# A change to a kernel

A Trainium2 kernel in raw Bass. Each change is traced through the code before it is run; then its result is given, and at the end why.

## The inputs

From the reference program:

~~~python
kernel_name = 'mk_conv_seq_d1_conv_nchw256_22ac59'
~~~

The reference program's inputs, by name, type and shape:

~~~text
x: float32 [8, 256, 56, 56]
L0_conv_xq_w: float32 [512, 128]
L0_conv_xq_b: float32 [512]
L0_conv_xk_w: float32 [512, 128]
L0_conv_xk_b: float32 [512]
L0_conv_xv_w: float32 [512, 128]
L0_conv_xv_b: float32 [512]
L0_conv_xp_w: float32 [128, 512]
L0_conv_xp_b: float32 [128]
L0_conv_rel_x: float32 [4, 3136]
L0_conv_yq_w: float32 [512, 128]
L0_conv_yq_b: float32 [512]
L0_conv_yk_w: float32 [512, 128]
L0_conv_yk_b: float32 [512]
L0_conv_yv_w: float32 [512, 128]
L0_conv_yv_b: float32 [512]
L0_conv_yp_w: float32 [128, 512]
L0_conv_yp_b: float32 [128]
L0_conv_rel_y: float32 [4, 3136]
L0_conv_cp_w: float32 [256, 256]
L0_conv_cp_b: float32 [256]
L0_conv_m1_w: float32 [512, 256]
L0_conv_m1_b: float32 [512]
L0_conv_m2_w: float32 [256, 512]
L0_conv_m2_b: float32 [256]
L0_conv_ls1: float32 [256, 1, 1]
L0_conv_ls2: float32 [256, 1, 1]
~~~

## The kernel

This version passes the check below. Parts that the changes do not touch are left out, as marked.

~~~python
from contextlib import ExitStack
import concourse.bass as bass
from concourse import mybir
F32 = mybir.dt.float32
F32R = mybir.dt.float32r
ALU = mybir.AluOpType
ACT = mybir.ActivationFunctionType
AX_X = mybir.AxisListType.X
P = 128
B, DIM, L = 8, 256, 56
HW = L * L
NH = 4
# ... lines 13 to 15 left out
T = DIM // P
FT = 2 * DIM // P
SEQ = 4
BLK = 2 * SEQ * L
STEPS_IMG = L // (2 * SEQ)
STEPS = B * STEPS_IMG
LAST = STEPS - STEPS_IMG
LQ = L // NH
PAD = 64
QW = 2 * SEQ * L
NCOL = 30
C_QB, C_VB, C_PB, C_CPB, C_M1B, C_M2B, C_LS1, C_LS2 = 0, 8, 16, 18, 20, 24, 26, 28
def axial_block_kernel(nc, x, wq, wk, wv, wpT, cpT, m1T, m2T, columns, ls_rows, rel_tiled, out):
    ctx = ExitStack()
    with ctx:
        def sb(name, shape, dt=F32):
            return ctx.enter_context(nc.sbuf_tensor(name, shape, dt))
# ... lines 33 to 40 left out
        u_hi = sb("u_hi", [P, T, NH, P], F32R)
        u_lo = sb("u_lo", [P, T, NH, P], F32R)
        u_bias = sb("u_bias", [P, T, NH])
        o_w = sb("o_w", [P, T, NH, NH, P])
        o_bias = sb("o_bias", [P, T, NH])
# ... lines 46 to 53 left out
        y_image = sb("y_image", [P, 2 * HW])
        x_raw = sb("x_raw", [P, BLK])
        x_hi = sb("x_hi", [P, T, BLK], F32R)
        x_lo = sb("x_lo", [P, T, BLK], F32R)
        x_pad = sb("x_pad", [P, T, 2 * SEQ, PAD])
        u = sb("u", [P, T, 2 * SEQ, NH, PAD])
# ... lines 60 to 62 left out
        expd = sb("expd", [P, QW])
        row_max = sb("row_max", [P, 8])
        row_sum = sb("row_sum", [P, 8])
        row_rec = sb("row_rec", [P, 8])
# ... lines 67 to 85 stand in the diff
        st_cp = ax[:, 0:T * DIM].rearrange("p (t o) -> p t o", t=T)
        st_m1 = ax[:, T * DIM:3 * T * DIM].rearrange("p (t o) -> p t o", t=T)
        st_m2 = hid[:, :, 0:DIM]
        ps_score = bank("ps_score")
        ps_pt = bank("ps_pt")
        ps_z = [bank("ps_z0"), bank("ps_z1")]
        ps_un = [bank("ps_un0"), bank("ps_un1")]
        ps_mlp = [bank("ps_mlp0"), bank("ps_mlp1")]
        ps_o = [ps_un[1], ps_score, ps_pt, ps_z[0]]
# ... lines 95 to 105 left out
        stored = sem("stored")
# ... lines 107 to 112 left out
        pt_done = sem("pt_done")
# ... lines 114 to 121 left out
        inverted = sem("inverted")
        prob_made = sem("prob_made")
        z_done = sem("z_done")
        z0_out = sem("z0_out")
        z1_out = sem("z1_out")
        u_done = sem("u_done")
        u_out = sem("u_out")
        o_done = sem("o_done")
        o_out = sem("o_out")
        cpin_x_made = sem("cpin_x_made")
        cpin_y_made = sem("cpin_y_made")
        cpinhi_made = sem("cpinhi_made")
# ... lines 134 to 136 left out
        net_made = sem("net_made")
        nethi_made = sem("nethi_made")
# ... lines 139 to 142 left out
        hidlo_a_made = sem("hidlo_a_made")
        hidlo_b_made = sem("hidlo_b_made")
        m2_done = sem("m2_done")
        out_made = sem("out_made")
        x_v = x
        out_v = out
        def chunk_of(ap, c, t0, nt):
            src = ap[bass.ds(c // STEPS_IMG, 1), t0 * P:(t0 + nt) * P, bass.ds((c % STEPS_IMG) * BLK, BLK)]
            return src.rearrange("b (t p) n -> p (b t) n", p=P)
# ... lines 152 to 157 left out
        def _(sp):
# ... lines 159 to 163 left out
            sp.dma_start(st_m2, m2T.rearrange("(t p) o -> p t o", p=P)).then_inc(weights_in, 16)
            for q in range(STEPS_IMG):
                sp.dma_start(y_image[:, q * BLK:(q + 1) * BLK], chunk_of(x_v, q, 1, 1)[:, 0, :]).then_inc(y_loaded, 16)
            sp.dma_start(x_raw[:, :], chunk_of(x_v, 0, 0, 1)[:, 0, :]).then_inc(x_loaded, 16)
            def load_y(s):
                sp.wait_ge(xpad_made, 2 * s + 2)
                sp.wait_ge(xlo_made, 2 * s + 2)
                n = s + STEPS_IMG
                at = (n // STEPS_IMG) % 2 * HW + n % STEPS_IMG * BLK
                sp.dma_start(y_image[:, bass.ds(at, BLK)], chunk_of(x_v, n, 1, 1)[:, 0, :]).then_inc(y_loaded, 16)
            def load_x(s):
                sp.wait_ge(xpad_made, 2 * s - 1)
                sp.wait_ge(xlo_made, 2 * s - 1)
# ... lines 177 to 218 stand in the diff
            mm = nc.tensor.matmul
            pe.wait_ge(weights_in, 16 * 11)
            pe.wait_ge(rel_in, 16 * (1 + 2 * T * NH + 2))
            for b in range(T):
# ... lines 223 to 225 left out
                for h in range(NH):
                    mm(ps_un[0][:, h * P:(h + 1) * P], st_q[:, b, h], st_k[:, b, h], start=True, stop=True)
                    mm(ps_o[h][:, :], st_v[:, b, h], st_p[:, b].rearrange("p m o -> p (m o)"), start=True, stop=True)
                for h in range(NH):
                    mm(ps_mlp[0][:, h:h + 1], st_k[:, b, h], cols[:, C_QB + b * NH + h:C_QB + b * NH + h + 1],
                       start=True, stop=True)
                for m in range(NH):
                    last = mm(ps_mlp[1][:, 0:NH], st_p[:, b, m], cols[:, C_VB + b * NH:C_VB + (b + 1) * NH],
                              start=(m == 0), stop=(m == NH - 1))
# ... lines 235 to 241 stand in the diff
            pe.wait_ge(ident_made, 2)
            pe.wait_ge(pads_zeroed, 3)
            pe.wait_ge(prep_act, 2)
            pe.wait_ge(prep_dve, 21)
            def three(ps, w_hi, w_lo, a_hi, a_lo, first, last):
                mm(ps, w_lo, a_hi, start=first, stop=False)
                mm(ps, w_hi, a_lo, start=False, stop=False)
                return mm(ps, w_hi, a_hi, start=False, stop=last)
            def values_t(g, k):
                br, kk = k // 2, k % 2
                pe.wait_ge(xpad_made, g // 2 + 1 if isinstance(g, int) else 2 * ((g - k) // 4) + br + 1)
                if not isinstance(g, int) or g:
                    pe.wait_ge(z0_out, g)
                    pe.wait_ge(xtlo_made, g)
                for pair in range(2):
                    last = nc.tensor.transpose(ps_z[0][:, pair * P:(pair + 1) * P],
# ... lines 258 to 260 left out
            def scores(g, blk, k):
                br, kk = k // 2, k % 2
# ... lines 263 to 265 left out
                for pair in range(2):
                    for hp in range(2):
                        for sq in range(2):
                            n = 4 * kk + 2 * pair + sq
                            at = ((pair * 2 + hp) * 2 + sq) * L
                            last = mm(ps_score[:, at:at + L],
# ... lines 272 to 274 left out
            def probs_t(g):
# ... lines 276 to 278 left out
                for n in range(4):
                    last = nc.tensor.transpose(ps_pt[:, n * P:(n + 1) * P],
                                               prob[:, 2 * n:2 * n + 2, :].rearrange("p s j -> p (s j)"),
                                               ident[:, :])
                last.then_inc(pt_done, 1)
            def weigh(g, k, more):
                pe.wait_ge(pthi_made, g + 2)
                pe.wait_ge(ptlo_made, g + 2)
                pe.wait_ge(xthi_made, g + 1)
                pe.wait_ge(xtlo_made, g + 2 if more else g + 1)
                pe.wait_ge(z1_out, g + 1)
                pe.wait_ge(z0_out, g + 1)
                for pair in range(2):
                    for sq in range(2):
                        rows = slice(PAD * sq, PAD * sq + L)
                        last = three(ps_z[sq][:, pair * NH * L:(pair + 1) * NH * L], xt_hi[rows, k % 2, pair, :],
# ... lines 295 to 317 stand in the diff
                    if first:
                        pe.wait_ge(out_made, 2 * c + 1 + t)
                    else:
                        pe.wait_ge(hid_made, 4 * c - 1 + t)
                for i in range(T):
                    pe.wait_ge(cpinhi_made, 2 * c + 3 + i)
                    pe.wait_ge((cpinlo_x_made, cpinlo_y_made)[i], c + 1)
                    for t in range(T):
                        last = three(ps_mlp[t][:, 0:BLK], cp_hi[:, i, t * P:(t + 1) * P],
                                     cp_lo[:, i, t * P:(t + 1) * P], cpin_hi[:, i, :], cpin_lo[:, i, :],
                                     i == 0, i == T - 1)
                        if i == T - 1:
                            last.then_inc(cp_done, 1)
            def expand(c, t, first=True):
                pe.wait_ge(nethi_made, c + 1)
                pe.wait_ge(netlo_made, c + 1)
                if t >= 2:
                    pe.wait_ge(hid_made, 4 * c + t - 1)
                elif first:
                    pe.wait_ge(net_made, 2 * c + 1 + t)
                else:
                    pe.wait_ge(out_made, 2 * c + 1 + t)
                for i in range(T):
                    last = three(ps_mlp[t % 2][:, 0:BLK], m1_hi[:, i, t * P:(t + 1) * P],
                                 m1_lo[:, i, t * P:(t + 1) * P], net_hi[:, i, :], net_lo[:, i, :],
                                 i == 0, i == T - 1)
                last.then_inc(m1_done, 1)
            def contract(c, first=True):
                for t in range(T):
                    if first:
                        pe.wait_ge(hid_made, 4 * c + 3 + t)
                    else:
                        pe.wait_ge(net_made, 2 * c + 3 + t)
                    for i in range(FT):
                        if t == 0 and i % 2 == 0:
                            pe.wait_ge(hidhi_made, 2 * c + 3 + i // 2)
                            pe.wait_ge(hidlo_a_made if i == 0 else hidlo_b_made, c + 2)
                        last = three(ps_mlp[t][:, 0:BLK], m2_hi[:, i, t * P:(t + 1) * P],
# ... lines 356 to 371 stand in the diff
                    more = not (last and k == 3)
                    if more:
                        values_t(g + 1, (k + 1) % 4)
# ... lines 375 to 414 stand in the diff
                if more:
                    compress(c + 1, first=False)
                contract(c, first=not more)
            compress(LAST)
            last_image(LAST)
            with pe.Fori(LAST + 1, STEPS - 1) as c:
                last_image(c)
            last_image(STEPS - 1, more=False)
        @block.scalar
        def _(act):
            act.dma_start(cols[:, :], columns).then_inc(rel_in, 16)
            for n in range(2):
                act.dma_start(ls_bc[:, n, :], ls_rows[n:n + 1, :].to_broadcast([P, DIM])).then_inc(rel_in, 16)
            act.wait_ge(rel_zeroed, 1)
            for b in range(T):
                for h in range(NH):
                    w = 2 * L - 1
                    src = rel_tiled[b, h, L - 1:L - 1 + L * (w - 1)].rearrange("(i j) -> i j", j=w - 1)[:, 0:L]
# ... lines 433 to 440 left out
            act.sem_inc(pthi_made, 1)
            act.sem_inc(cpinhi_made, 2)
            act.sem_inc(z1_out, 1)
            def query_out(m, blk, h, br, bk):
                act.wait_ge(u_done, m + 1)
                if not isinstance(m, int) or blk:
                    act.wait_ge(s_done, 2 * blk)
                nc.scalar.activation(u[:, br, :, h, 0:L], ps_un[bk][:, 0:BLK].rearrange("p (s i) -> p s i", i=L),
                                     ACT.Identity, bias=u_bias[:, br, h:h + 1]).then_inc(u_out, 1)
            def exps(g):
                act.wait_ge(shifted, g + 1)
# ... lines 452 to 470 stand in the diff
                    act.wait_ge(z_done, g + 1)
# ... lines 472 to 506 stand in the diff
                    act.wait_ge(hidlo_a_made, c + 1)
                    act.wait_ge(hidlo_b_made, c + 1)
                act.wait_ge(m1_done, 4 * c + t + 5)
                nc.scalar.activation(hid[:, t, :], ps_mlp[t % 2][:, 0:BLK], ACT.Gelu,
                                     bias=cols[:, C_M1B + t:C_M1B + t + 1]).then_inc(hid_made, 1)
            act.wait_ge(prep_dve, 21)
            act.wait_ge(pads_zeroed, 3)
            for m in range(6):
# ... lines 515 to 541 stand in the diff
            nc.vector.memset(x_pad[:, :, :, :], 0.0).then_inc(pads_zeroed, 1)
            nc.vector.memset(u[:, :, :, :, :], 0.0).then_inc(pads_zeroed, 1)
            nc.vector.memset(prob[:, :, :], 0.0).then_inc(pads_zeroed, 1)
# ... lines 545 to 547 left out
            for b in range(T):
# ... lines 549 to 551 left out
                nc.vector.scalar_tensor_tensor(out=u_lo[:, b].rearrange("p h c -> p (h c)"), in0=ps_un[0][:, :],
                                               scalar=SCALE, in1=u_hi[:, b].rearrange("p h c -> p (h c)").bitcast(F32),
                                               op0=ALU.mult, op1=ALU.subtract).then_inc(prep_dve, 1)
# ... lines 555 to 563 left out
            for i in range(FT):
                last = nc.vector.tensor_tensor(st_m2[:, i, :], st_m2[:, i, :], ls_bc[:, 1, :], ALU.mult)
# ... lines 566 to 579 left out
            nc.vector.tensor_tensor(cp_lo[:, :, :], st_cp, cp_hi[:, :, :].bitcast(F32),
                                    ALU.subtract).then_inc(prep_dve, 1)
# ... lines 582 to 588 stand in the diff
            dve.sem_inc(ptlo_made, 1)
            dve.sem_inc(stored, 16)
            def split_hi(blk, s, br):
                if br == 0:
                    dve.wait_ge(x_loaded, 16 * s + 16)
                    src = x_raw[:, :].rearrange("p (s i) -> p s i", i=L)
                else:
                    dve.wait_ge(y_loaded, 16 * STEPS_IMG * (s // STEPS_IMG + 1))
                    src = y_block(y_image, s)
                if not isinstance(blk, int) or blk >= 2:
                    dve.wait_ge(u_done, 4 * blk - 4)
                nc.vector.tensor_scalar(x_hi[:, br, :].rearrange("p (s i) -> p s i", i=L), src, 1.0, None,
                                        ALU.mult).then_inc(xhi_made, 1)
            def pad(blk, s, br):
                src = x_raw[:, :].rearrange("p (s i) -> p s i", i=L) if br == 0 else y_block(y_image, s)
# ... lines 604 to 607 left out
            def softmax_a(g, k):
                br = k // 2
# ... lines 610 to 630 left out
            def values_out(g, k):
                dve.wait_ge(xt_done, g + 1)
                if not isinstance(g, int) or g:
                    dve.wait_ge(z_done, g)
                nc.vector.tensor_copy(xt_hi[:, k % 2].rearrange("p a c -> p (a c)"),
                                      ps_z[0][:, 0:2 * P]).then_inc(xthi_made, 1)
                dve.wait_ge(xthi_made, g + 1)
                nc.vector.tensor_tensor(xt_lo[:, k % 2].rearrange("p a c -> p (a c)"), ps_z[0][:, 0:2 * P],
                                        xt_hi[:, k % 2].rearrange("p a c -> p (a c)").bitcast(F32),
                                        ALU.subtract).then_inc(xtlo_made, 1)
            def probs_lo(g):
                dve.wait_ge(pthi_made, g + 2)
                dve.wait_ge(z_done, g + 1)
                nc.vector.tensor_tensor(pt_lo[:, :, :].rearrange("p a (h m i) -> p (a h) m i", m=NH, i=LQ),
# ... lines 645 to 662 stand in the diff
                    more = not (last and k == 3)
# ... lines 664 to 711 stand in the diff
                    dve.wait_ge(cp_done, 2 * c + t + 3)
                    dve.wait_ge(stored, free)
                    dve.wait_ge(tail_loaded, 16 * c + 16)
                    nc.vector.scalar_tensor_tensor(out=nets[buf][:, t, :], in0=ps_mlp[t][:, 0:BLK],
                                                   scalar=cp_bias[:, t:t + 1], in1=x_tail[:, t, :],
                                                   op0=ALU.add, op1=ALU.add).then_inc(net_made, 1)
            def split_hidden_hi(c, t):
                dve.wait_ge(m2_done, 2 * c + 2)
                dve.wait_ge(hid_made, 4 * c + t + 2)
                nc.vector.tensor_copy(hid_hi[:, t:t + 2, :].rearrange("p t n -> p (t n)"),
                                      hid[:, t:t + 2, :].rearrange("p t n -> p (t n)")).then_inc(hidhi_made, 1)
            def split_hidden_lo(c):
                dve.wait_ge(hidhi_made, 2 * c + 3)
                nc.vector.tensor_tensor(hid_lo[:, 0:2, :].rearrange("p t n -> p (t n)"),
                                        hid[:, 0:2, :].rearrange("p t n -> p (t n)"),
                                        hid_hi[:, 0:2, :].rearrange("p t n -> p (t n)").bitcast(F32),
                                        ALU.subtract).then_inc(hidlo_a_made, 1)
            def add_out(c, buf):
                for t in range(T):
                    dve.wait_ge(m2_done, 2 * c + t + 3)
                    nc.vector.scalar_tensor_tensor(out=nets[buf][:, t, :], in0=ps_mlp[t][:, 0:BLK],
                                                   scalar=m2_bias[:, t:t + 1], in1=nets[buf][:, t, :],
                                                   op0=ALU.add, op1=ALU.add).then_inc(out_made, 1)
            for b in range(T):
                split_hi(b, 0, b)
                pad(b, 0, b)
# ... lines 738 to 768 stand in the diff
            pool.wait_ge(ident_made, 1)
            nc.gpsimd.affine_select(out=ident[:, :], in_=ident[:, :], compare_op=ALU.not_equal, fill=1.0, base=0,
                                    pattern=[[-1, P]], channel_multiplier=1).then_inc(ident_made, 1)
            pool.wait_ge(pads_zeroed, 3)
            def split_lo(blk, s, br):
                pool.wait_ge(xhi_made, blk + 1)
                pool.wait_ge(ident_made, 2)
                src = x_raw[:, :].rearrange("p (s i) -> p s i", i=L) if br == 0 else y_block(y_image, s)
# ... lines 777 to 805 stand in the diff
                pool.wait_ge(hidhi_made, 2 * c + 4)
                nc.gpsimd.tensor_tensor(hid_lo[:, 2:4, :].rearrange("p t n -> p (t n)"),
# ... lines 808 to 850 stand in the diff
    from concourse.bass_utils import run_bass_kernel_spmd
    p = {k.removeprefix("L0_conv_"): np.asarray(v) for k, v in inputs.items()}
# ... lines 853 to 856 left out
    w = 2 * L - 1
# ... lines 858 to 878 left out
~~~

## The check

Each version is built for the chip and then run in the instruction-level simulator with its race detector on. The run must end, and the outputs must be finite and agree with the reference within bounds. A version can fail by a data race, a semaphore race, a deadlock, NaN or inf, wrong values, a read of memory that it has not written, or a refusal by the build. The simulator fills memory that was never written with NaN and refuses most reads of bytes that still belong to an earlier tile.

## Change 1, to the kernel above

~~~diff
--- before.py
+++ after.py
@@ -67,19 +67,21 @@
         prob = sb("prob", [P, 8, PAD])
         pt_hi = sb("pt_hi", [P, 2, NH * L], F32R)
         pt_lo = sb("pt_lo", [P, 2, NH * L], F32R)
-        z = sb("z", [P, NH, NH, 2 * SEQ, LQ])
+        z = sb("z", [P, T, NH, NH, 2 * SEQ, LQ])
         ax = sb("ax", [P, HW])
         ay = sb("ay", [P, 2 * HW])
         x_tail = sb("x_tail", [P, T, BLK])
-        cpin = sb("cpin", [P, T, BLK])
         cpin_hi = sb("cpin_hi", [P, T, BLK], F32R)
         cpin_lo = sb("cpin_lo", [P, T, BLK], F32R)
-        nets = [sb("net0", [P, T, BLK]), sb("net1", [P, T, BLK])]
+        net = sb("net", [P, T, BLK])
         net_hi = sb("net_hi", [P, T, BLK], F32R)
         net_lo = sb("net_lo", [P, T, BLK], F32R)
         hid = sb("hid", [P, FT, BLK])
         hid_hi = sb("hid_hi", [P, FT, BLK], F32R)
         hid_lo = sb("hid_lo", [P, FT, BLK], F32R)
+        y_spare = y_image[:, 0:2 * T * BLK].rearrange("p (a t n) -> p a t n", a=2, t=T)
+        nets = [net[:, :, :], y_spare[:, 0]]
+        cpins = [hid[:, 0:T, :], y_spare[:, 1]]
         stage = ay[:, 0:2 * 4 * NH * P].rearrange("p (b w h c) -> p b w h c", b=2, w=4, h=NH) \
             if 2 * HW >= 2 * 4 * NH * P else None
         st_q, st_k, st_v, st_p = (stage[:, :, w] for w in range(4))
@@ -177,42 +179,43 @@
                 sp.dma_start(x_raw[:, :], chunk_of(x_v, s, 0, 1)[:, 0, :]).then_inc(x_loaded, 16)
             def load_tail(c):
                 sp.dma_start(x_tail[:, :, :], chunk_of(x_v, c, 0, T)).then_inc(tail_loaded, 16)
-            def step(s, y=False, xr=False, tail=False, more=False):
+            def store(c, buf):
+                sp.wait_ge(out_made, 2 * c + 4)
+                sp.dma_start(chunk_of(out_v, c, 0, T), nets[buf]).then_inc(stored, 16)
+            def step(s, y=False, xr=False, tail=False, out=False):
                 c = s - STEPS_IMG
                 if y:
                     load_y(s)
-                if more:
-                    sp.wait_ge(net_made, 2 * c + 2)
-                    load_tail(c + 1)
+                if out:
+                    store(c - 1, 0)
                 if xr:
                     load_x(s + 2)
                 if tail:
-                    sp.wait_ge(out_made, 2 * c + 4)
-                    sp.dma_start(chunk_of(out_v, c, 0, T), nets[0][:, :, :]).then_inc(stored, 16)
+                    sp.wait_ge(net_made, 2 * c + 2)
+                    load_tail(c + 1)
             def last_image(c, buf, more=True):
                 if more:
                     sp.wait_ge(net_made, 2 * c + 4)
                     load_tail(c + 2)
-                sp.wait_ge(out_made, 2 * c + 4)
-                sp.dma_start(chunk_of(out_v, c, 0, T), nets[buf][:, :, :]).then_inc(stored, 16)
+                store(c, buf)
             load_x(1)
             with sp.Fori(0, STEPS_IMG) as s:
                 step(s, y=True, xr=True)
             load_tail(0)
-            with sp.Fori(STEPS_IMG, STEPS - STEPS_IMG) as s:
-                step(s, y=True, xr=True, tail=True, more=True)
+            step(STEPS_IMG, y=True, xr=True, tail=True)
+            with sp.Fori(STEPS_IMG + 1, STEPS - STEPS_IMG) as s:
+                step(s, y=True, xr=True, tail=True, out=True)
             with sp.Fori(STEPS - STEPS_IMG, STEPS - 2) as s:
-                step(s, xr=True, tail=True, more=True)
+                step(s, xr=True, tail=True, out=True)
             for s in range(STEPS - 2, STEPS):
-                step(s, tail=True, more=True)
-            sp.wait_ge(net_made, 2 * LAST + 2)
-            load_tail(LAST + 1)
+                step(s, tail=True, out=True)
+            last_image(LAST - 1, 0)
             with sp.Fori(LAST, STEPS - 3, 2) as c:
-                last_image(c, 0)
-                last_image(c + 1, 1)
-            last_image(STEPS - 3, 0)
-            last_image(STEPS - 2, 1, more=False)
-            last_image(STEPS - 1, 0, more=False)
+                last_image(c, 1)
+                last_image(c + 1, 0)
+            last_image(STEPS - 3, 1)
+            last_image(STEPS - 2, 0, more=False)
+            last_image(STEPS - 1, 1, more=False)
             sp.wait_ge(stored, 16 * (STEPS + 1))
         @block.tensor
         def _(pe):
@@ -235,7 +238,7 @@
                 last.then_inc(prep_mm, 1)
             pe.sem_inc(s_done, 2)
             pe.sem_inc(z_done, 1)
-            pe.sem_inc(o_done, 1)
+            pe.sem_inc(o_done, 3)
             pe.sem_inc(cp_done, 2)
             pe.sem_inc(m1_done, 4)
             pe.sem_inc(m2_done, 2)
@@ -295,23 +298,27 @@
                                      xt_lo[rows, k % 2, pair, :], pt_hi[rows, pair, :], pt_lo[rows, pair, :],
                                      True, True)
                 last.then_inc(z_done, 1)
-            def queries(m, blk, h, bk, free):
-                br = h[1]
+            def queries(blk, br, h, bk, free):
                 pe.wait_ge(xhi_made, blk + 1)
                 pe.wait_ge(xlo_made, blk + 1)
                 if free is not None:
                     pe.wait_ge(*free)
-                three(ps_un[bk][:, 0:BLK], u_hi[:, br, h[0]], u_lo[:, br, h[0]], x_hi[:, br, :], x_lo[:, br, :],
+                three(ps_un[bk][:, 0:BLK], u_hi[:, br, h], u_lo[:, br, h], x_hi[:, br, :], x_lo[:, br, :],
                       True, True).then_inc(u_done, 1)
-            def project(blk, br, g, bk, free):
-                pe.wait_ge(z0_out, g + 2)
-                pe.wait_ge(z1_out, g + 2)
-                pe.wait_ge(*free)
+            def project(g, br, half, bk):
+                pe.wait_ge(z0_out, g + 1)
+                pe.wait_ge(z1_out, g + 1)
+                if isinstance(g, int) and g > 4 * STEPS - 4:
+                    pe.wait_ge(u_out, 2 * NH * STEPS)
+                    pe.wait_ge(o_out, g)
+                else:
+                    pe.wait_ge(u_out, 2 * g + 5)
                 n = BLK // NH
-                for h in range(NH):
+                for h in range(2):
                     for m in range(NH):
-                        last = mm(ps_un[bk][:, h * n:(h + 1) * n], o_w[:, br, h, m],
-                                  z[:, h, m].rearrange("p s i -> p (s i)"), start=(m == 0), stop=(m == NH - 1))
+                        last = mm(ps_un[bk][:, h * n:(h + 1) * n], o_w[:, br, 2 * half + h, m],
+                                  z[:, br, 2 * half + h, m].rearrange("p s i -> p (s i)"),
+                                  start=(m == 0), stop=(m == NH - 1))
                 last.then_inc(o_done, 1)
             def compress(c, first=True):
                 for t in range(T):
@@ -356,16 +363,7 @@
                                      m2_lo[:, i, t * P:(t + 1) * P], hid_hi[:, i, :], hid_lo[:, i, :],
                                      i == 0, i == FT - 1)
                     last.then_inc(m2_done, 1)
-            jobs = [("y", 0), ("u", 0), ("u", 1), ("u", 2), ("u", 3), ("x", 0), ("u", 4), ("u", 5), ("u", 6), ("u", 7)]
-            first_u = {1: 1, 2: 2, 3: 3, 4: 4, 6: 5, 7: 6, 8: 7, 9: 8}
-            def freed(s, n):
-                j = n - 2
-                if j < 0:
-                    return u_out, 8 * s + 6 - (1 if j == -2 else 0)
-                if jobs[j][0] == "u":
-                    return u_out, 8 * s + 6 + first_u[j]
-                return o_out, 2 * s + (2 if jobs[j][0] == "y" else 3)
-            def step(s, tail, first=False, last=False):
+            def step(s, tail=False, out=False, first=False, last=False):
                 c = s - STEPS_IMG
                 for k in range(4):
                     g = 4 * s + k
@@ -375,40 +373,34 @@
                     probs_t(g)
                     if more:
                         scores(g + 1, 2 * s + (k + 1) // 2, (k + 1) % 4)
-                    n = (1, 3, 6, 8)[k]
-                    if k == 0 and not first:
-                        project(2 * s - 1, 1, g - 1, 0, freed(s, 0))
-                    if k == 2:
-                        project(2 * s, 0, g - 1, 1, (u_out, 8 * s + 8) if last else freed(s, 5))
-                    if k % 2 == 0:
-                        weigh(g, k, more)
-                    for hh in range(2):
-                        if not (last and k > 0):
-                            head = 2 * ((k + 3) % 2) + hh
-                            free = freed(s, n + hh)
-                            if first and k == 0:
-                                free = u_out, 6 if hh == 0 else 5
-                            queries(None, 2 * s + (k + 3) // 2, (head, (k + 3) // 2 % 2), (n + hh) % 2, free)
-                    if k % 2:
-                        weigh(g, k, more)
-                    if tail and k == 0:
+                    if not (first and k < 2):
+                        project(g, 0 if k >= 2 else 1, k % 2, k % 2)
+                    weigh(g, k, more)
+                    if not (last and k > 0):
+                        br = (k + 3) // 2 % 2
+                        queries(2 * s + (k + 3) // 2, br, 2 * ((k + 3) % 2), 1 - k % 2, (u_out, 2 * g + 6))
+                        queries(2 * s + (k + 3) // 2, br, 2 * ((k + 3) % 2) + 1, k % 2, (o_out, g + 2))
+                    if out and k == 0:
+                        contract(c - 1)
+                    if tail and k == 1:
                         compress(c)
-                    if tail and k == 1:
-                        for t in range(FT):
-                            expand(c, t)
-                    if tail and k == 3:
-                        contract(c)
+                    if tail and k >= 2:
+                        expand(c, 2 * k - 4)
+                        expand(c, 2 * k - 3)
             for m in range(6):
-                queries(m, m // 4, (m % 4, m // 4), m % 2, (u_out, m - 1) if m >= 2 else None)
+                queries(m // 4, m // 4, m % 4, m % 2, (u_out, m - 1) if m >= 2 else None)
             values_t(0, 0)
             scores(0, 0, 0)
-            step(0, False, first=True)
+            step(0, first=True)
             with pe.Fori(1, STEPS_IMG) as s:
-                step(s, False)
-            with pe.Fori(STEPS_IMG, STEPS - 1) as s:
-                step(s, True)
-            step(STEPS - 1, True, last=True)
-            project(2 * STEPS - 1, 1, 4 * STEPS - 1, 0, (u_out, 8 * STEPS))
+                step(s)
+            step(STEPS_IMG, tail=True)
+            with pe.Fori(STEPS_IMG + 1, STEPS - 1) as s:
+                step(s, tail=True, out=True)
+            step(STEPS - 1, tail=True, out=True, last=True)
+            project(4 * STEPS, 1, 0, 0)
+            project(4 * STEPS + 1, 1, 1, 1)
+            contract(LAST - 1)
             def last_image(c, more=True):
                 for t in range(FT):
                     expand(c, t, first=isinstance(c, int) and c == LAST)
@@ -452,19 +444,16 @@
                 if not isinstance(g, int) or g:
                     act.wait_ge(prob_made, g)
                 nc.scalar.activation(expd[:, :], score[:, :], ACT.Exp).then_inc(exped, 1)
-            def step(s, tail, last=False):
+            def z_out(g, k):
+                act.wait_ge(z_done, g + 2)
+                if k % 2 == 0:
+                    act.wait_ge(o_done, g + 1)
+                for sq, made in ((0, z0_out), (1, z1_out)):
+                    src = ps_z[sq][:, 0:2 * NH * L].rearrange("p (a n i) -> p a n i", a=2, i=LQ)
+                    dst = z[:, k // 2].rearrange("p h m (q a s) i -> p q s a (h m) i", q=2, a=2)[:, k % 2, sq]
+                    nc.scalar.activation(dst, src, ACT.Copy).then_inc(made, 1)
+            def step(s, tail=False, first=False, last=False):
                 c = s - STEPS_IMG
-                def z_out(g, k):
-                    act.wait_ge(z_done, g + 2)
-                    if k % 2 == 0:
-                        act.wait_ge(o_done, 2 * s + k // 2 + 1)
-                    take_z(nc.scalar, 1, k).then_inc(z1_out, 1)
-                def queries_out(k):
-                    n = (1, 3, 6, 8)[k]
-                    for hh in range(2):
-                        if not (last and k > 0):
-                            query_out(8 * s + 2 * k + 6 + hh, 2 * s + (k + 3) // 2, 2 * ((k + 3) % 2) + hh,
-                                      (k + 3) // 2 % 2, (n + hh) % 2)
                 for k in range(4):
                     g = 4 * s + k
                     act.wait_ge(pt_done, g + 1)
@@ -472,35 +461,31 @@
                     nc.scalar.activation(pt_hi[:, :, :].rearrange("p a (h m i) -> p (a h) m i", m=NH, i=LQ),
                                          ps_pt[:, :].rearrange("p (n i m) -> p n m i", i=PAD // NH, m=NH)[:, :, :, 0:LQ],
                                          ACT.Copy).then_inc(pthi_made, 1)
-                    if tail and k == 0:
+                    if tail and k == 1:
                         split_cpin(c, 0)
-                    if k % 2:
-                        queries_out(k)
+                    if tail and k == 2:
+                        split_net(c, 0)
                     if not (last and k == 3):
                         exps(g + 1)
-                    if tail and k == 0:
+                    if tail and k == 1:
                         split_cpin(c, 1)
                     z_out(g, k)
-                    if k % 2 == 0:
-                        queries_out(k)
-                    if tail and k == 0:
-                        split_net(c, 0)
-                    if tail and k == 1:
-                        for t in range(FT):
-                            hidden(c, t)
-            def take_z(eng, sq, k):
-                src = ps_z[sq][:, 0:2 * NH * L].rearrange("p (a n i) -> p a n i", a=2, i=LQ)
-                dst = z[:, :, :, :, :].rearrange("p h m (q a s) i -> p q s a (h m) i", q=2, a=2)[:, k % 2, sq]
-                return eng.activation(dst, src, ACT.Copy)
-            def split_cpin(c, t):
+                    if not (last and k > 0):
+                        for hh in range(2):
+                            query_out(2 * g + 6 + hh, 2 * s + (k + 3) // 2, 2 * ((k + 3) % 2) + hh,
+                                      (k + 3) // 2 % 2, (k + 1 + hh) % 2)
+                    if tail and k >= 2:
+                        hidden(c, 2 * k - 4)
+                        hidden(c, 2 * k - 3)
+            def split_cpin(c, t, buf=0):
                 act.wait_ge((cpin_x_made, cpin_y_made)[t], c + 1)
                 act.wait_ge(cp_done, 2 * c + 2)
-                nc.scalar.activation(cpin_hi[:, t, :], cpin[:, t, :], ACT.Copy).then_inc(cpinhi_made, 1)
+                nc.scalar.activation(cpin_hi[:, t, :], cpins[buf][:, t, :], ACT.Copy).then_inc(cpinhi_made, 1)
             def split_net(c, buf):
                 act.wait_ge(net_made, 2 * c + 2)
                 act.wait_ge(m1_done, 4 * c + 4)
                 nc.scalar.activation(net_hi[:, :, :].rearrange("p t n -> p (t n)"),
-                                     nets[buf][:, :, :].rearrange("p t n -> p (t n)"), ACT.Copy).then_inc(nethi_made, 1)
+                                     nets[buf].rearrange("p t n -> p (t n)"), ACT.Copy).then_inc(nethi_made, 1)
             def hidden(c, t):
                 if t == 0:
                     act.wait_ge(hidhi_made, 2 * c + 2)
@@ -515,27 +500,27 @@
                 query_out(m, m // 4, m % 4, m // 4, m % 2)
             exps(0)
             with act.Fori(0, STEPS_IMG) as s:
-                step(s, False)
+                step(s)
             with act.Fori(STEPS_IMG, STEPS - 1) as s:
-                step(s, True)
-            step(STEPS - 1, True, last=True)
+                step(s, tail=True)
+            step(STEPS - 1, tail=True, last=True)
             def last_image(c, buf, more=True):
                 hidden(c, 0)
                 hidden(c, 1)
                 if more:
-                    split_cpin(c + 1, 0)
-                    split_cpin(c + 1, 1)
+                    split_cpin(c + 1, 0, 1)
+                    split_cpin(c + 1, 1, 1)
                 hidden(c, 2)
                 hidden(c, 3)
                 if more:
                     split_net(c + 1, 1 - buf)
-            split_cpin(LAST, 0)
-            split_cpin(LAST, 1)
-            split_net(LAST, 0)
+            split_cpin(LAST, 0, 1)
+            split_cpin(LAST, 1, 1)
+            split_net(LAST, 1)
             with act.Fori(LAST, STEPS - 1, 2) as c:
-                last_image(c, 0)
-                last_image(c + 1, 1)
-            last_image(STEPS - 1, 0, more=False)
+                last_image(c, 1)
+                last_image(c + 1, 0)
+            last_image(STEPS - 1, 1, more=False)
         @block.vector
         def _(dve):
             nc.vector.memset(rel[:, :, :, :, :], 0.0).then_inc(rel_zeroed, 1)
@@ -582,7 +567,7 @@
             dve.wait_ge(prep_dve, 21)
             dve.wait_ge(pads_zeroed, 3)
             dve.sem_inc(z0_out, 1)
-            dve.sem_inc(o_out, 2)
+            dve.sem_inc(o_out, 3)
             dve.sem_inc(hidhi_made, 2)
             dve.sem_inc(hidlo_a_made, 1)
             dve.sem_inc(out_made, 2)
@@ -645,18 +630,26 @@
                                         ps_pt[:, :].rearrange("p (n i m) -> p n m i", i=PAD // NH, m=NH)[:, :, :, 0:LQ],
                                         pt_hi[:, :, :].rearrange("p a (h m i) -> p (a h) m i", m=NH, i=LQ)
                                         .bitcast(F32), ALU.subtract).then_inc(ptlo_made, 1)
-            def attention_out(s, br, bk, tail):
-                dve.wait_ge(o_done, 2 * s + br + 2)
-                src = ps_un[bk][:, 0:BLK].rearrange("p (n s i) -> p n s i", n=NH, i=LQ)
+            def attention_out(g, s, br, half, tail):
+                dve.wait_ge(o_done, g + 2)
+                src = ps_un[half][:, 0:BLK // 2].rearrange("p (n s i) -> p n s i", n=2, i=LQ)
                 if br == 0:
                     if tail:
                         dve.wait_ge(cpin_x_made, s - STEPS_IMG + 1)
                     dst = ax[:, bass.ds(s % STEPS_IMG * BLK, BLK)].rearrange("p (s n i) -> p n s i", n=NH, i=LQ)
                 else:
                     dst = y_block(ay, s).rearrange("p s (n i) -> p n s i", n=NH)
-                bias = o_bias[:, br, :].unsqueeze(2).unsqueeze(3).to_broadcast([P, NH, 2 * SEQ, LQ])
-                nc.vector.tensor_tensor(dst, src, bias, ALU.add).then_inc(o_out, 1)
-            def step(s, tail, first=False, last=False):
+                heads = slice(2 * half, 2 * half + 2)
+                bias = o_bias[:, br, heads].unsqueeze(2).unsqueeze(3).to_broadcast([P, 2, 2 * SEQ, LQ])
+                nc.vector.tensor_tensor(dst[:, heads], src, bias, ALU.add).then_inc(o_out, 1)
+            def normalise(g):
+                dve.wait_ge(inverted, g + 1)
+                if not isinstance(g, int) or g:
+                    dve.wait_ge(pt_done, g)
+                nc.vector.tensor_tensor(prob[:, :, 0:L], expd[:, :].rearrange("p (n j) -> p n j", j=L),
+                                        row_rec[:, :].unsqueeze(2).to_broadcast([P, 8, L]),
+                                        ALU.mult).then_inc(prob_made, 1)
+            def step(s, tail=False, out=False, first=False, last=False):
                 c = s - STEPS_IMG
                 for k in range(4):
                     g = 4 * s + k
@@ -664,48 +657,44 @@
                     if more:
                         values_out(g + 1, (k + 1) % 4)
                     probs_lo(g)
+                    if out and k == 0:
+                        split_hidden_hi(c - 1, 2)
+                    if tail and k == 3:
+                        split_hidden_hi(c, 0)
                     if more:
                         softmax_a(g + 1, (k + 1) % 4)
-                    if tail and k == 2:
-                        split_hidden_hi(c, 2)
+                    if k < 2 and not first:
+                        attention_out(g, s - 1, 1, k, tail)
+                    if k >= 2:
+                        attention_out(g, s, 0, k - 2, tail)
+                    if tail and k == 1:
+                        add_input_y(c)
                     if more:
                         softmax_b(g + 1)
-                    if k == 0 and not first:
-                        attention_out(s - 1, 1, 0, tail)
-                    if k == 0 and tail:
-                        add_input_y(c)
-                        split_cpin_y(c)
-                    if k == 2:
-                        attention_out(s, 0, 1, tail)
-                    dve.wait_ge(z_done, g + 2)
-                    if k % 2 == 0:
-                        dve.wait_ge(o_done, 2 * s + k // 2 + 1)
-                    src = ps_z[0][:, 0:2 * NH * L].rearrange("p (a n i) -> p a n i", a=2, i=LQ)
-                    dst = z[:, :, :, :, :].rearrange("p h m (q a s) i -> p q s a (h m) i", q=2, a=2)[:, k % 2, 0]
-                    nc.vector.tensor_copy(dst, src).then_inc(z0_out, 1)
+                        normalise(g + 1)
                     if not last:
                         if k % 2 == 0:
                             split_hi(2 * s + 2 + k // 2, s + 1, k // 2)
                         else:
                             pad(2 * s + 2 + k // 2, s + 1, k // 2)
-                    if tail and k == 0:
+                    if out and k == 0:
+                        add_out(c - 1, 0)
+                    if tail and k == 1:
+                        split_cpin_y(c)
                         add_net(c, 0, 16 * c + 16)
-                    if tail and k == 1:
-                        split_hidden_hi(c, 0)
+                    if tail and k == 3:
                         split_hidden_lo(c)
-                    if tail and k == 3:
-                        add_out(c, 0)
-            def add_input_y(c):
-                dve.wait_ge(o_out, 2 * (STEPS_IMG * (c // STEPS_IMG) + STEPS_IMG) + 2)
+            def add_input_y(c, buf=0):
+                dve.wait_ge(o_out, 4 * (STEPS_IMG * (c // STEPS_IMG) + STEPS_IMG) + 3)
                 dve.wait_ge(cpinhi_made, 2 * c + 2)
                 dve.wait_ge(tail_loaded, 16 * c + 16)
                 at = c % STEPS_IMG * BLK + c // STEPS_IMG % 2 * HW
-                nc.vector.tensor_tensor(cpin[:, 1, :], ay[:, bass.ds(at, BLK)], x_tail[:, 1, :],
+                nc.vector.tensor_tensor(cpins[buf][:, 1, :], ay[:, bass.ds(at, BLK)], x_tail[:, 1, :],
                                         ALU.add).then_inc(cpin_y_made, 1)
-            def split_cpin_y(c):
+            def split_cpin_y(c, buf=0):
                 dve.wait_ge(cp_done, 2 * c + 2)
                 dve.wait_ge(cpinhi_made, 2 * c + 4)
-                nc.vector.tensor_tensor(cpin_lo[:, 1, :], cpin[:, 1, :], cpin_hi[:, 1, :].bitcast(F32),
+                nc.vector.tensor_tensor(cpin_lo[:, 1, :], cpins[buf][:, 1, :], cpin_hi[:, 1, :].bitcast(F32),
                                         ALU.subtract).then_inc(cpinlo_y_made, 1)
             def add_net(c, buf, free):
                 for t in range(T):
@@ -738,31 +727,36 @@
             values_out(0, 0)
             softmax_a(0, 0)
             softmax_b(0)
-            step(0, False, first=True)
+            normalise(0)
+            step(0, first=True)
             with dve.Fori(1, STEPS_IMG) as s:
-                step(s, False)
-            with dve.Fori(STEPS_IMG, STEPS - 1) as s:
-                step(s, True)
-            step(STEPS - 1, True, last=True)
+                step(s)
+            step(STEPS_IMG, tail=True)
+            with dve.Fori(STEPS_IMG + 1, STEPS - 1) as s:
+                step(s, tail=True, out=True)
+            step(STEPS - 1, tail=True, out=True, last=True)
             def last_image(c, buf, more=True):
                 if more:
-                    add_input_y(c + 1)
+                    add_input_y(c + 1, 1)
                 split_hidden_hi(c, 0)
                 if more:
-                    split_cpin_y(c + 1)
+                    split_cpin_y(c + 1, 1)
                 split_hidden_lo(c)
                 split_hidden_hi(c, 2)
                 if more:
                     add_net(c + 1, 1 - buf, 16 * c + 16)
                 add_out(c, buf)
-            attention_out(STEPS - 1, 1, 0, True)
-            add_input_y(LAST)
-            split_cpin_y(LAST)
-            add_net(LAST, 0, 16 * LAST + 16)
+            split_hidden_hi(LAST - 1, 2)
+            attention_out(4 * STEPS, STEPS - 1, 1, 0, True)
+            attention_out(4 * STEPS + 1, STEPS - 1, 1, 1, True)
+            add_input_y(LAST, 1)
+            split_cpin_y(LAST, 1)
+            add_out(LAST - 1, 0)
+            add_net(LAST, 1, 16 * LAST)
             with dve.Fori(LAST, STEPS - 1, 2) as c:
-                last_image(c, 0)
-                last_image(c + 1, 1)
-            last_image(STEPS - 1, 0, more=False)
+                last_image(c, 1)
+                last_image(c + 1, 0)
+            last_image(STEPS - 1, 1, more=False)
         @block.gpsimd
         def _(pool):
             nc.gpsimd.memset(ident[:, :], 0.0).then_inc(ident_made, 1)
@@ -777,29 +771,24 @@
                 nc.gpsimd.tensor_tensor(x_lo[:, br, :].rearrange("p (s i) -> p s i", i=L), src,
                                         x_hi[:, br, :].rearrange("p (s i) -> p s i", i=L).bitcast(F32),
                                         ALU.subtract).then_inc(xlo_made, 1)
-            def normalise(g):
-                pool.wait_ge(inverted, g + 1)
-                if not isinstance(g, int) or g:
-                    pool.wait_ge(pt_done, g)
-                nc.gpsimd.tensor_tensor(prob[:, :, 0:L], expd[:, :].rearrange("p (n j) -> p n j", j=L),
-                                        row_rec[:, :].unsqueeze(2).to_broadcast([P, 8, L]),
-                                        ALU.mult).then_inc(prob_made, 1)
-            def add_input_x(c):
-                pool.wait_ge(o_out, 2 * (STEPS_IMG * (c // STEPS_IMG) + STEPS_IMG) + 1)
+            def add_input_x(c, buf=0):
+                if buf == 0:
+                    pool.wait_ge(hidlo_a_made, c + 1)
+                pool.wait_ge(o_out, 4 * (STEPS_IMG * (c // STEPS_IMG) + STEPS_IMG) + 1)
                 pool.wait_ge(tail_loaded, 16 * c + 16)
                 pool.wait_ge(ident_made, 2)
-                nc.gpsimd.tensor_tensor(cpin[:, 0, :], ax[:, bass.ds(c % STEPS_IMG * BLK, BLK)], x_tail[:, 0, :],
+                nc.gpsimd.tensor_tensor(cpins[buf][:, 0, :], ax[:, bass.ds(c % STEPS_IMG * BLK, BLK)], x_tail[:, 0, :],
                                         ALU.add).then_inc(cpin_x_made, 1)
-            def split_cpin_x(c):
+            def split_cpin_x(c, buf=0):
                 pool.wait_ge(cp_done, 2 * c + 2)
                 pool.wait_ge(cpinhi_made, 2 * c + 3)
-                nc.gpsimd.tensor_tensor(cpin_lo[:, 0, :], cpin[:, 0, :], cpin_hi[:, 0, :].bitcast(F32),
+                nc.gpsimd.tensor_tensor(cpin_lo[:, 0, :], cpins[buf][:, 0, :], cpin_hi[:, 0, :].bitcast(F32),
                                         ALU.subtract).then_inc(cpinlo_x_made, 1)
             def split_net(c, buf):
                 pool.wait_ge(nethi_made, c + 1)
                 pool.wait_ge(m1_done, 4 * c + 4)
                 nc.gpsimd.tensor_tensor(net_lo[:, :, :].rearrange("p t n -> p (t n)"),
-                                        nets[buf][:, :, :].rearrange("p t n -> p (t n)"),
+                                        nets[buf].rearrange("p t n -> p (t n)"),
                                         net_hi[:, :, :].rearrange("p t n -> p (t n)").bitcast(F32),
                                         ALU.subtract).then_inc(netlo_made, 1)
             def split_hidden(c):
@@ -808,43 +797,43 @@
                                         hid[:, 2:4, :].rearrange("p t n -> p (t n)"),
                                         hid_hi[:, 2:4, :].rearrange("p t n -> p (t n)").bitcast(F32),
                                         ALU.subtract).then_inc(hidlo_b_made, 1)
-            def step(s, tail, last=False):
+            def step(s, tail=False, out=False, last=False):
                 c = s - STEPS_IMG
-                for k in range(4):
-                    if tail and k == 0:
-                        add_input_x(c)
-                        split_cpin_x(c)
-                    if tail and k == 1:
-                        split_net(c, 0)
-                    if not (last and k == 3):
-                        normalise(4 * s + k + 1)
-                    if not last and k % 2 == 0:
-                        split_lo(2 * s + 2 + k // 2, s + 1, k // 2)
-                    if tail and k == 2:
-                        split_hidden(c)
+                if out:
+                    split_hidden(c - 1)
+                if tail:
+                    add_input_x(c)
+                if not last:
+                    split_lo(2 * s + 2, s + 1, 0)
+                if tail:
+                    split_cpin_x(c)
+                    split_net(c, 0)
+                if not last:
+                    split_lo(2 * s + 3, s + 1, 1)
             pool.sem_inc(hidlo_b_made, 1)
             for b in range(T):
                 split_lo(b, 0, b)
-            normalise(0)
             with pool.Fori(0, STEPS_IMG) as s:
-                step(s, False)
-            with pool.Fori(STEPS_IMG, STEPS - 1) as s:
-                step(s, True)
-            step(STEPS - 1, True, last=True)
+                step(s)
+            step(STEPS_IMG, tail=True)
+            with pool.Fori(STEPS_IMG + 1, STEPS - 1) as s:
+                step(s, tail=True, out=True)
+            step(STEPS - 1, tail=True, out=True, last=True)
             def last_image(c, buf, more=True):
                 if more:
-                    add_input_x(c + 1)
-                    split_cpin_x(c + 1)
+                    add_input_x(c + 1, 1)
+                    split_cpin_x(c + 1, 1)
                 split_hidden(c)
                 if more:
                     split_net(c + 1, 1 - buf)
-            add_input_x(LAST)
-            split_cpin_x(LAST)
-            split_net(LAST, 0)
+            split_hidden(LAST - 1)
+            add_input_x(LAST, 1)
+            split_cpin_x(LAST, 1)
+            split_net(LAST, 1)
             with pool.Fori(LAST, STEPS - 1, 2) as c:
-                last_image(c, 0)
-                last_image(c + 1, 1)
-            last_image(STEPS - 1, 0, more=False)
+                last_image(c, 1)
+                last_image(c + 1, 0)
+            last_image(STEPS - 1, 1, more=False)
 def kernel(**inputs):
     import numpy as np
     import concourse.bacc as bacc
~~~

### Trace

1. The diff in order.
   - SBUF: `z` gains a T dimension. `cpin` and the second net buffer go. `cpins[0]` becomes `hid[:, 0:T]`; `nets[1]` and `cpins[1]` become `y_spare` in `y_image`.
   - SP: `store(c - 1, 0)` comes one step later, and the final loop swaps buffers.
   - PE: `o_done` starts at 3. `project` does two heads per call, in every k. `queries` uses new banks and counts. `contract(c - 1)` moves to k=0 of the next step, `compress` to k=1, `expand` to k=2 and 3. Two final `project` calls are added.
   - ACT: `z_out` copies both `ps_z` banks and increments `z0_out` and `z1_out`. The split and hidden stages move.
   - DVE: `o_out` starts at 3. `attention_out` works in halves, `normalise` moves here, and the copy that incremented `z0_out` goes.
   - Pool: `normalise` goes, and the order of the tail work changes.

2. Constants: L=56, BLK=448, STEPS_IMG=7, STEPS=56, LAST=49. Space per partition: `z` was 1792 floats and is now 3584, so it adds 7168 bytes. `cpin` and `net1` give back 2 × 3584 = 7168 bytes. The sum is unchanged.

3. Does `cpins[0]` in `hid[:, 0:2]` overwrite live hidden values? Pool waits `hidlo_a_made, c + 1`. That is the initial 1 plus c splits, so block c-1 has been read by both the hi and lo splits. DVE writes hid[:, 1] after its own `split_hidden_lo(c - 1)`. ACT's `hidden(c, 0)` waits `m1_done` 4c+5. That needs `expand(c, 0)`, which follows `compress(c)`, and `compress(c)` waits both cpinlo semaphores. The reads of cpin therefore end before hid is rewritten.

4. Does `y_spare` (columns 0 to 1791) meet live y data? Its first write is `add_input_x(LAST, 1)`, after `o_out` 4·56+1 = 225. The last image is 7, whose half starts at column 3136. The last `load_y` has n=55 and also targets that half. Image 6, in half 0, was consumed long before, so the alias closes.

5. `ps_un` banks, with m = 2g+6 and 2g+7 as the queries of iteration g.
   - `project(g)` takes bank k%2, last used by query m=2g+4, whose readout makes u_out 2g+5. The wait is `2 * g + 5`.
   - The first query takes bank 1-k%2, last used by m=2g+5, and waits 2g+6.
   - The second takes bank k%2 after `project(g)` and waits `o_out, g + 2`. With an initial 3 and the first project at g=2, `attention_out(2)` gives 4 = g+2.
   - At g=0, m=6 in bank 1 waits u_out 6, which covers m=4 and m=5. ACT's `(k + 1 + hh) % 2` names the same banks.
   - At g=220 the last queries are m=446 and 447, giving u_out 448 = 2·NH·STEPS. `project(221)` waits 448 and `o_out` 221, the readout of project(219). These counts agree.

6. Is a `z` plane rewritten early? At k=0 ACT waits `o_done, g + 1`, which is the project of g-1 (k=3), the last reader of plane 0. At k=2 the same wait covers the project at k=1, the last reader of plane 1. At k=1 and 3 the preceding ACT copy has already waited. This closes.

7. `z0_out` now has increments from two engines: DVE's initial `dve.sem_inc(z0_out, 1)` and ACT's copies. Can a wait be met by either? `weigh(0)` waits z0_out 1, and ACT's first increment waits `z_done` 2, which comes only from `weigh(0)`. The DVE increment is therefore ordered first.

8. Main loop, tail part.
   - c=0, s=7: `add_input_x` waits o_out 29, given by `attention_out(27)`. `add_input_y` waits 31, given by `attention_out(29)`, which is just ahead of it on DVE in k=1.
   - `add_net(c)` waits stored 16c+16. The initial 16 plus c stores meets it, since SP's `store(c - 1, 0)` needs out_made 2c+2 from `add_out(c - 1)` in k=0.
   - `compress(c)` waits out_made 2c+1+t, also from that `add_out`.
   - `contract(c - 1)` waits hid_made 4c-1+t, given at k=3 of the previous step.
   
   Pool's `split_net` waits ACT's k=2, ahead of the `split_lo(2s+3)` that k=3 needs. No cycle appears.

9. DVE `normalise(g + 1)` waits `inverted` g+2 and `pt_done` g+1. ACT's next `exps` waits `prob_made`, still incremented once per g. ACT's `exps(g + 1)` stands before `z_out(g)`, so DVE is not held by the z copy.

10. Now the values of z0_out at the end. ACT calls `z_out(g, k)` once for every g from 0 to 223, with no condition in the last step either. After `z_out(j)` the value is j+2, so `z_out(223)` brings z0_out to 225. ACT calls no `z_out` outside `step`, so 225 is final. z1_out has the same initial 1 and ends at 225 too.

11. The PE tail runs `project(4 * STEPS, 1, 0, 0)` and then `project(4 * STEPS + 1, 1, 1, 1)`. For g=224, `pe.wait_ge(z0_out, g + 1)` asks 225 and is met. For g=225 it asks 226. Could another increment supply it? That would need a `z_out(224)`, and no such call exists. Could a left-out line start the semaphore at 2? The replaced final call `project(2 * STEPS - 1, 1, 4 * STEPS - 1, 0, ...)` asked g+2 = 225, and `weigh(g)` asks g+1 for the copy of g-1. Both fit an initial value of 1, the printed increment.

12. Consequences: PE stops ahead of the last half projection, so o_done stays at 226. DVE's `attention_out(4 * STEPS + 1, ...)` waits o_done 227 and stops. `contract(LAST - 1)` never runs, so SP's store of block 48 never gets out_made 2·48+4 = 100. ACT and Pool soon wait on products of these. The branch inside `project` treats g > 220 specially for u_out and o_out but leaves the z waits at g+1.

13. Weighing: the main-loop buffers, banks and counts traced above close. The wait for 226 on a semaphore that ends at 225 is met on every schedule, after the loops and before any final output. The forecast is a hang in the PE tail.

Verdict before the run: it deadlocks (chance of passing: 4 in 100).

### Result

The version deadlocked.

~~~text
DeadlockException: Deadlock detected!
simulate(): machine quiescent with 6 timeline(s) still parked — deadlock:
  The program has branches, so an instruction said to be still to come may never run.
  Core 0: PE is stuck at I-2093 (EventSemaphore, just before kernel.py:319): z0_out (Sem130) is 225 and must be >= 226. Everything found on this core that adds to it has run; DVE I-2966 (EventSemaphore, just after kernel.py:565) is the last in program order.
  Core 0: ACT is stuck at I-2813 (EventSemaphore, just before kernel.py:483): cpin_y_made (Sem137) is 49 and must be >= 50. DVE I-3879 (TensorTensor, kernel.py:692) would add 1, but comes 2 instructions after I-3875, where DVE is stuck; 2 more instructions would add to it.
  Core 0: SP is stuck at I-308 (DMACopy, kernel.py:181): net_made (Sem142) is 98 and must be >= 100. DVE I-3890 (TensorScalarPtr, kernel.py:704) would add 1, but comes 8 instructions after I-3875, where DVE is stuck; 5 more instructions would add to it.
  Core 0: PL is stuck at I-4240 (EventSemaphore, just before kernel.py:790): nethi_made (Sem143) is 49 and must be >= 50. ACT I-2817 (Activation, kernel.py:487) would add 1, but comes 3 instructions after I-2813, where ACT is stuck; 2 more instructions would add to it.
  Core 0: DVE is stuck at I-3875 (TensorTensor, kernel.py:644): o_done (Sem134) is 226 and must be >= 227. PE I-2102 (Matmult, kernel.py:319) would add 1, but comes 9 instructions after I-2093, where PE is stuck.
~~~

## Trying a fix

Steps 10 and 11 found this fault. The message has PE stuck with z0_out at 225 against 226, which is `project(4 * STEPS + 1, 1, 1, 1)` asking `g + 1`. z1_out has the same unreachable count. The repair must cap both waits at 225, made by the copy of g=223, the last write of z.

~~~diff
--- before.py
+++ after.py
@@ -307,6 +307,7 @@
                       True, True).then_inc(u_done, 1)
             def project(g, br, half, bk):
-                pe.wait_ge(z0_out, g + 1)
-                pe.wait_ge(z1_out, g + 1)
+                copied = min(g + 1, 4 * STEPS + 1) if isinstance(g, int) else g + 1
+                pe.wait_ge(z0_out, copied)
+                pe.wait_ge(z1_out, copied)
                 if isinstance(g, int) and g > 4 * STEPS - 4:
                     pe.wait_ge(u_out, 2 * NH * STEPS)
~~~

Only g=225 changes. Its z operands are complete at 225, so PE reaches o_done 227, DVE brings o_out to 227, and `add_input_y(LAST, 1)` goes on. `contract(LAST - 1)` then lets `add_out` reach out_made 100 for the store. The risk is the final image: its swapped buffers in `y_spare` and the counts of net_made and stored. Recounted, these agree, so a pass is likely. Chance of passing: 88 in 100.

The patched version passed the check.

The run confirms that 225 suffices for both z waits and that the final image's counts and swapped buffers hold in the simulator; the patched version was not run on a chip. It does not test the two capped waits separately. The patch cures the fault and gives up no overlap: g=225 still waits for every copy of `z`. The branch for `g > 4 * STEPS - 4` could have held the cap instead.

## Why change 1 failed

A wait for at least a count is met only if the increments ahead of it can reach that count. The code's own counts and the message give this rule. Before the change, one call after the loops projected the last branch and asked for g + 2 with g = 4 * STEPS - 1, exactly the final total. A chip would hang too: the Trainium skill's page on debugging hangs names unsatisfiable semaphore waits as a cause of kernel hangs.

The trace in hindsight. Step 11 decided it, on the total from step 10. Recounting bears both out.

Step 12 holds. The message adds where SP parks: in `last_image(LAST - 1, 0)`, at `sp.wait_ge(net_made, 2 * c + 4)`, with 98 against 100, ahead of block 48's store.

The patched version supports the closed doubts of steps 3 to 9 in the simulator, since it keeps those lines. Step 11 considered left-out increments of `z0_out`; the message rules them out.

To carry over. When a loop body's helper is also called after the loop with indices past the last trip, compare each wait in it with the final total of its semaphore: a special case for some waits (`u_out`, `o_out`) may leave others (`z0_out`, `z1_out`) one too high.
